# A change to a kernel

A Trainium2 kernel in raw Bass. Each change is traced through the code before it is run; then its result is given, and at the end why.

## The inputs

From the reference program:

~~~python
kernel_name = 'mk_decoder_preln_d1_seqx_r4_3bfc90'
~~~

The reference program's inputs, by name, type and shape:

~~~text
x: float32 [8, 256, 256]
ctx_1024: float32 [8, 256, 256]
L0_attn_in_proj_w: float32 [1160, 256]
L0_attn_conv_w: float32 [640, 4]
L0_attn_conv_b: float32 [640]
L0_attn_dt_bias: float32 [8]
L0_attn_A_log: float32 [8]
L0_attn_D: float32 [8]
L0_attn_ssm_norm_w: float32 [512]
L0_attn_out_proj_w: float32 [256, 512]
L0_attn_rms_w: float32 [256]
L0_attn_fc1_w: float32 [2048, 256]
L0_attn_fc2_w: float32 [256, 1024]
L0_xattn_igate_w: float32 [4, 768]
L0_xattn_igate_b: float32 [4]
L0_xattn_fgate_w: float32 [4, 768]
L0_xattn_fgate_b: float32 [4]
L0_xattn_out_w: float32 [256]
L0_ffn_w_gate: float32 [704, 256]
L0_ffn_w_up: float32 [704, 256]
L0_ffn_w_down: float32 [256, 704]
~~~

## The kernel

This version passes the check below. Parts that the changes do not touch are left out, as marked.

~~~python
from contextlib import ExitStack
import concourse.bass as bass
from concourse import mybir
F32 = mybir.dt.float32
I32 = mybir.dt.int32
BF16 = mybir.dt.bfloat16
ALU = mybir.AluOpType
ACT = mybir.ActivationFunctionType
AX = mybir.AxisListType
P = 128
B, S, D = 8, 256, 256
C = S // P
# ... lines 13 to 15 left out
NH, HD, NS = 8, 64, 64
CONV = 4
NCH = (DI + 2 * NS) // P
DIN = 2 * DI + 2 * NS + NH
# ... lines 20 to 38 left out
def middle(ap, n):
    return ap.unsqueeze(1).to_broadcast([ap.shape[0], n, ap.shape[1]])
# ... lines 41 to 59 left out
def build(nc, a, out):
    ctx = ExitStack()
    with ctx:
# ... lines 63 to 68 left out
        bank = [ps[:, k, :] for k in range(8)]
        m = Shared()
        m.nc, m.a, m.out, m.sb, m.plain, m.bank, m.ps = nc, a, out, sb, plain, bank, ps
# ... lines 72 to 80 left out
        m.head_c = sb("head_c", [P, 3, NH])
# ... lines 82 to 90 left out
        m.ident_h = sb("ident_h", [P, P], BF16)
        m.masked_h = sb("masked_h", [P, P], BF16)
# ... lines 93 to 95 left out
        def together(*parts):
            with ExitStack() as held, nc.Block() as m.block:
# ... lines 98 to 101 left out
        def allot_mamba(m):
            m.zs = sb("zs", [P, T, DI])
            m.xs = sb("xs", [P, T, DI])
            m.scores = sb("scores", [P, B, 3 * P])
            m.dt = sb("dt", [P, T, NH])
            m.da = sb("da", [P, T, NH])
            m.decay_to_end = sb("decay_to_end", [P, T, NH])
            m.decay_from_start = sb("decay_from_start", [P, T, NH])
# ... lines 110 to 115 left out
def softplus_finish(dve, done, exp_done, out, work, sign, before=2):
# ... lines 117 to 138 left out
class Quantiser:
    def __init__(self, dve, done, name, sb, width, lifted=None, small=None):
# ... lines 141 to 147 left out
        self.scale = small(f"{name}_scale", [P, self.nb])
        self.inv = small(f"{name}_inv", [P, self.nb])
    STEPS = 9
    STEPS_AWAY = 8
    def step(self, k, unit, x):
# ... lines 153 to 155 left out
        v, g, amax, scale, inv = self.v[:], self.g[:], self.amax[:], self.scale[:], self.inv[:]
        base = (self.STEPS_AWAY if away else self.STEPS) * unit
        if away and k == 5:
            return
        if k > 0 and not (away and k == 6):
            dve.wait_ge(done, base + (k if k <= 5 or not away else k - 1))
        if k == 0:
            dve.tensor_reduce(amax, blocks(x), AX.X, ALU.max, apply_absolute_value=True).then_inc(done, 1)
        elif k == 1:
            dve.tensor_scalar(scale, amax, 1.0 / 6.0, 1e-12, ALU.mult, ALU.max).then_inc(done, 1)
        elif k == 2:
            dve.reciprocal(inv, scale).then_inc(done, 1)
# ... lines 168 to 179 left out
        else:
            dve.scalar_tensor_tensor(blocks(x), blocks(v), -1.0, inner(scale, QB), ALU.mult, ALU.mult).then_inc(done, 1)
def masks(pool, m, filled, selected):
# ... lines 183 to 186 left out
    pool.memset(m.ident_h[:], 0.0)
    pool.memset(m.masked_h[:], 0.0)
# ... lines 189 to 191 left out
    def diagonal(t):
        return pool.affine_select(out=t, in_=t, pattern=[[-1, P]], compare_op=ALU.not_equal, fill=1.0,
                                  base=0, channel_multiplier=1)
    def not_after(t, fill):
        return pool.affine_select(out=t, in_=t, pattern=[[1, P]], compare_op=ALU.is_ge, fill=fill,
                                  base=0, channel_multiplier=-1)
    diagonal(m.ident[:]).then_inc(selected, 1)
    diagonal(m.ident_h[:])
    not_after(m.le[:], 0.0)
    not_after(m.masked_h[:], MASKED)
    pool.affine_select(out=m.gt[:], in_=m.gt[:], pattern=[[-1, P]], compare_op=ALU.is_gt, fill=0.0,
                       base=0, channel_multiplier=1).then_inc(selected, 1)
# ... lines 204 to 206 left out
def on(stage, unit, *args, n=B):
    if 0 <= unit < n:
        stage(unit, *args)
def program(m):
    nc, sb, bank, ps = m.nc, m.sb, m.bank, m.ps
# ... lines 212 to 223 left out
    heads = lambda ap: ap.rearrange("p (h c) -> p h c", h=NH)
    heads4 = lambda ap: ap.rearrange("p (h c) -> p h c", h=4)
# ... lines 226 to 229 left out
    e_own = sb("e_own", [P, NH * P])
    over_fold = carver(fold)
    e_conv = over_fold("e_conv", [P, NH * P])
    over_fold("conv_0_end", [P, NCH * S - NH * P])
# ... lines 234 to 236 left out
    e_w_in = over_fold("e_w_in", [P, C, NH * P])
    E = [[e_conv, e_own[:]], [e_w_in[:, 0, :], e_w_in[:, 1, :]]]
# ... lines 239 to 254 left out
    neg_a = sb("neg_a", [P, NH])
# ... lines 256 to 263 left out
    W = T * NH
# ... lines 265 to 272 left out
    rows_dram = nc.dram_tensor("segment_rows", (W, 6, P), BF16).ap()
    stationary = segs[:, 0:1024].bitcast(BF16).rearrange("p (r e) -> p r e", r=2)
    moving = segs[:, 1024:2048].bitcast(BF16).rearrange("p (r e) -> p r e", r=2)
    FLOOR, ON_GRID = -200.0, 1.5 * 2.0 ** 15
    ROWS_IN = 4 * 16
    over_z = carver(m.zs[:].rearrange("p t e -> p (t e)"))
    over_x = carver(m.xs[:].rearrange("p t e -> p (t e)"))
    over_u = carver(m.u_res[:].rearrange("p t e -> p (t e)"))
    over_g = carver(m.scores[:].rearrange("p b e -> p (b e)"))
    over_fold = carver(fold)
    over_xpad = carver(xpad_all)
    over_xF = carver(xF_all)
    over_segs = carver(segs)
    w_fc2 = over_z("w_fc2", [P, KM, D])
    ffn_w = over_z("ffn_w", [P, FFN_W])
    gate = over_x("gate", [P, 2, 2 * S])
    hid = over_x("hid", [P, 2, KM, S])
    q = over_x("q", [P, C, D])
    kT = over_x("kT", [P, 2, KD, S])
    v = over_x("v", [P, 2, C, XH * (XD + 1)])
    UNIT = FFN_W // B
    w_gu = over_fold("w_gu", [P, KD, 3 * GU_W])
    w_dn = over_fold("w_dn", [P, KF, D])
    k_mix = [over_fold("k_mix0", [P, KD, S])]
    gate_48 = over_u("gate_48", [3 * ROWS, S])
    lsp = [over_u(f"lsp{k}", [ROWS, S]) for k in range(5)]
    lf = over_u("lf", [ROWS, S])
    rows_of_ones = over_u("rows_of_ones", [ROWS, S])
    max_parts = over_u("max_parts", [ROWS, 3 * S // 2]).bitcast(BF16).rearrange("r (j t) -> r j t", j=3)
    cs, aT, top, nm, above = lsp
    w0 = [m.w_out[:].rearrange("p k (h t) -> p (k h) t", t=S), over_u("w0", [P, XH, S])]
    w1 = e_own[:].rearrange("p (r h t) -> p r h t", r=2, h=XH)
    k_mix.append(over_u("k_mix1", [P, KD, S]))
    max_dram = nc.dram_tensor("running_max", (2 * ROWS, 3, S), BF16).ap()
    rmax = bc[:].bitcast(BF16).rearrange("p (r e) -> p r e", r=2)
    h = over_g("h", [P, 2, C * XH, XD])
    sq = over_g("sq", [P, C * XH, XD])
    xf = over_g("xf", [P, 2, D])
    xT = over_g("xT", [P, 2, KD * P])
    y = over_g("y", [P, 2, D])
    hT = over_xpad("hT", [P, 2, KF, P])
    sg = over_xpad("sg", [P, 3 * GU])
    hf = over_xF("hf", [P, 2, KF * P])
    den = sb("den", [P, 2, C * XH])
    mu = sb("h_mean", [P, C * XH])
    var = sb("var", [P, 2, C * XH])
    rv = sb("rv", [P, 2, C * XH])
    f_st = sb("f_st", [P, 2, 6])
    f_mv = sb("f_mv", [P, 2, 2])
    f_ve = sb("f_ve", [P, 2, 1])
    f_rstd = sb("f_rstd", [P, 2, 1])
    f_shift = sb("f_shift", [P, 2, 1])
    by_chunk = lambda ap: ap.rearrange("p (c h) -> p c h", c=C)
    pieces3 = lambda ap: ap.rearrange("p (j n) -> p j n", j=3)
    s = m.plain(
# ... lines 328 to 334 stand in the diff
    x_in = [m.plain(f"x_in{b}")[f"x_in{b}"] for b in range(B)]
    rows_in = [m.plain(f"rows_in{r}")[f"rows_in{r}"] for r in range(2)]
    g = m.plain(
        "wq_step x_u k_in0 k_in1 fc1_ps gate_ready hid_ready fc2_ps x1_ready q_stats q_mv_ready q_ve_ready "
        "q_rstd_ready q_ready qT_ps qT_ready gates_ps gates_read gates_done ones_set ffn_w_in fc2_in w_turned w_saved "
        "chain_dve0 chain_dve1 chain_act0 chain_act1 tok_ps max_stored")
    chain_dve = (g["chain_dve0"], g["chain_dve1"])
    chain_act = (g["chain_act0"], g["chain_act1"])
    x = m.plain(
        "rmax_clear v_ones half_ps r_in0 r_in1 km_in0 km_in1 v_in0 v_in1 arg0_ps arg1_ps w0_exp w1_exp qk_ps w_ready "
        "num_ps post h_read c_ready sq_ready v_ready v_mean v_rstd hn_ready hn_scaled x2_ready")
    r_in, km_in, v_in = ((x[f"{n}0"], x[f"{n}1"]) for n in ("r_in", "km_in", "v_in"))
    f = m.plain(
        "f_stats f_mv_ready f_ve_ready f_rstd_ready f_shift_ready xf_norm xq_step xT_ps fxT_ready gu_ps sg_ready h_prod "
        "hq_step h_lifted x_lifted hT_ps hT_ready dn_ps y_ready y_out0 y_out1 pads_zero dn_zero")
    y_out = (f["y_out0"], f["y_out1"])
    k_in = (g["k_in0"], g["k_in1"])
    wq = Quantiser(nc.vector, g["wq_step"], "wq", over_z, UNIT)
    hq = Quantiser(nc.vector, f["hq_step"], "hq", over_segs, FF, f["h_lifted"])
    xq = Quantiser(nc.vector, f["xq_step"], "xq", over_xF, D, f["x_lifted"], over_segs)
    W_GROUPS = 9
    TAPS = [(m.conv_w, "conv_w"), (m.conv_b, "conv_b"), (m.head_c, "head_c")]
    LATER = [(m.norm_w, "norm_w"), (m.rms_w, "rms_w"), (m.w_out, "w_out"), (m.gate_w, "gate_w"),
             (m.gate_rows, "gate_rows"), (m.out_w, "out_w"), (m.w_fc1, "w_fc1")]
    XN_MOVES = 5
    MLP_SLOTS = 2 * B + 1
    arg1_bank = lambda b: bank[7] if b > 0 else bank[1]
    q_bank = lambda b: bank[6] if b < B - 1 else bank[0]
    x_bank = lambda t: bank[2] if t > 0 else bank[5]
    tok_at = lambda half: bank[5][:, 0:2 * C * ROWS] if half == 0 else bank[0][:, S + C * ROWS:S + 3 * C * ROWS]
    xn_bank = lambda b: bank[5] if b >= XN_MOVES else bank[7]
    ring = lambda n: (n + 1) % 2
    block = m.block
    @block.sync
    def _(sp):
        src = m.a["x"].rearrange("(t p) d -> p t d", p=P)
        for b in range(B):
            here = slice(C * b, C * (b + 1))
            sp.dma_start(m.x_res[:, here, :], src[:, here, :]).then_inc(x_in[b], 16)
            if b == 1:
                for kk in range(KD):
                    sp.dma_start(w_in[:, kk, :], m.a["w_in"][:, kk, :]).then_inc(s["w_in_in"], 16)
        for dst, name in LATER:
            sp.dma_start(dst[:], m.a[name]).then_inc(s["later_in"], 16)
        sp.wait_ge(s["pieces_ready"], 1)
        sp.dma_start(rows_dram, pieces.rearrange("p g k t -> p (g k) t")).then_inc(s["seg_stored"], 16)
        sp.wait_ge(s["segs_set"], 1)
        for n in range(T):
            r = n % 2
            after(sp, s["seg_ps"], 2 * (n - 1))
            for half in range(2):
                src = rows_dram[n * NH:(n + 1) * NH, 3 * half:3 * half + 3, :].rearrange("h k t -> k h t")
                to = 6 * half
                sp.dma_start(moving[to:to + 3, r, :].rearrange("k (h t) -> k h t", h=NH), src)\
                  .then_inc(rows_in[r], 16)
                sp.dma_start(stationary[to + 3:to + 6, r, :].rearrange("k (h t) -> k h t", h=NH), src)\
# ... lines 391 to 410 left out
                             m.a["ctx"][n * P:(n + 1) * P, :].rearrange("p (h e) -> p h e", h=XH))\
                  .then_inc(v_in[b % 2], 16)
        def store_max(half):
            sp.wait_ge(chain_dve[half], PARTS_AT)
            sp.dma_start(max_dram[half * ROWS:(half + 1) * ROWS], max_parts).then_inc(g["max_stored"], 16)
        def load_max(b):
            sp.wait_ge(g["max_stored"], 16 * (b // EARLY + 1))
            sp.wait_ge(x["rmax_clear"], 1)
            after(sp, x["arg1_ps"], b - 1)
            sp.dma_start(rmax[0:3, b % 2, :].rearrange("j (h t) -> j h t", h=XH),
                         max_dram[b * XH:(b + 1) * XH].rearrange("h j t -> j h t")).then_inc(r_in[b % 2], 16)
        def store(t):
            sp.wait_ge(f["y_ready"], t + 1)
            sp.dma_start(m.out[t], y[:, t % 2, :]).then_inc(y_out[t % 2], 16)
        load_gate_k(0)
        load_gate_k(1)
        load_k(0)
        load_v(0)
        load_v(1)
        for slot in range(SLOTS):
            if slot % 2 == 0:
                on(load_gate_k, slot // 2, n=B if slot >= 4 else 0)
            if slot == 8:
                load_k(1)
            for half in range(2):
                if slot == CHAIN[half] + 1:
                    store_max(half)
            if slot == CHAIN[0] + 1:
                load_max(0)
                load_max(1)
            ahead = slot - MIX - 1 + 2
            if ahead >= 2:
                on(load_k, ahead)
                on(load_v, ahead - 1 if ahead > 2 else B)
                on(load_max, ahead)
            on(store, slot - FWD - 5, n=T)
        for each in y_out:
            sp.wait_ge(each, 16 * (T // 2))
    @block.gpsimd
    def _(pool):
        pool.memset(ones, 1.0)
        masks(pool, m, s["filled"], s["selected"])
        def rstds(b):
            pool.wait_ge(s["ln_mv"], b + 1)
            pool.tensor_scalar(ve[:, b, :], mv[:, b, :, 1], LN_EPS, None, ALU.add).then_inc(s["ln_ve"], 1)
            pool.wait_ge(s["ln_ve"], b + 1)
            pool.tensor_tensor(rstd[:, b, :], ve[:, b, :], m.minus_half[:, 0:C], ALU.pow).then_inc(s["ln_rstd"], 1)
        def sum_weights():
            pool.wait_ge(s["later_in"], 16 * len(LATER))
            pool.memset(m.gate_pad[:], 0.0).then_inc(s["gate_clear"], 1)
            pool.wait_ge(s["gate_clear"], 1)
            for i, at in enumerate((12, 44)):
                cols = slice(i * XH, (i + 1) * XH)
                pool.tensor_copy(m.gate_pad[:, 0:KD, at:at + XH], m.gate_w[:, 0:KD, cols])
# ... lines 465 to 470 stand in the diff
                pool.wait_ge(s["xs_saved"], n + 1)
                pool.wait_ge(s["g_ps"], B)
                after(pool, s["yg_ready"], n - 1)
                pool.tensor_tensor(heads(dx[:, c, :]), heads(m.xs[:, n, :]), inner(m.head_c[:, 2, :], HD), ALU.mult)\
                    .then_inc(s["dx_ready"], 1)
        def norm_gate(b):
            pool.wait_ge(s["ms_ready"], C * (b + 1))
            pool.tensor_scalar(ms[:, b, :], ms[:, b, :], 1.0 / DI, LN_EPS, ALU.mult, ALU.add).then_inc(s["ms_mean"], 1)
            pool.wait_ge(s["ms_mean"], b + 1)
            pool.tensor_tensor(rs[:, b, :], ms[:, b, :], m.minus_half[:, 0:C], ALU.pow).then_inc(s["rs_ready"], 1)
        def norm_sum(b):
            pool.wait_ge(s["ms2_ready"], C * (b + 1))
            pool.tensor_scalar(ms2[:, b, :], ms2[:, b, :], 1.0 / D, LN_EPS, ALU.mult, ALU.add)\
                .then_inc(s["ms2_mean"], 1)
            pool.wait_ge(s["ms2_mean"], b + 1)
            pool.tensor_tensor(rs2[:, b, :], ms2[:, b, :], m.minus_half[:, 0:C], ALU.pow).then_inc(s["rs2_ready"], 1)
        def q_rstds(b):
            pool.wait_ge(g["q_mv_ready"], b + 1)
            pool.tensor_scalar(q_ve[:, b, :], q_mv[:, b, :, 1], LN_EPS, None, ALU.add).then_inc(g["q_ve_ready"], 1)
            pool.wait_ge(g["q_ve_ready"], b + 1)
            pool.tensor_tensor(q_rstd[:, b, :], q_ve[:, b, :], m.minus_half[:, 0:C], ALU.pow)\
                .then_inc(g["q_rstd_ready"], 1)
        def add_mamba(b):
            pool.wait_ge(s["u2_ready"], b + 1)
            here = slice(C * b, C * (b + 1))
            pool.tensor_tensor(m.x_res[:, here, :], m.x_res[:, here, :], m.u_res[:, here, :], ALU.add)\
                .then_inc(g["x_u"], 1)
        def clear_for_mixer():
            pool.wait_ge(s["ygT_ps"], T)
            pool.wait_ge(s["o_ps"], T)
            pool.memset(rmax, 0.0).then_inc(x["rmax_clear"], 1)
            pool.memset(v, 1.0).then_inc(x["v_ones"], 1)
            pool.memset(hf[:, :, 3 * GU:], 0.0).then_inc(f["pads_zero"], 1)
            pool.wait_ge(f["pads_zero"], 1)
        def clear_for_rest():
            pool.wait_ge(s["xnT_ps"], B)
            pool.wait_ge(g["q_rstd_ready"], 4)
            pool.memset(w_dn[FF - (KF - 1) * P:, KF - 1, :], 0.0).then_inc(f["dn_zero"], 1)
            pool.wait_ge(f["dn_zero"], 1)
            pool.wait_ge(g["x_u"], B)
            pool.wait_ge(s["xn_ready"], B)
            pool.memset(rows_of_ones, 1.0).then_inc(g["ones_set"], 1)
        def mix_rstds(b):
            p = b % 2
            pool.wait_ge(x["v_ready"], b + 1)
            after(pool, x["hn_ready"], b - 1)
            pool.tensor_scalar(var[:, p, :], var[:, p, :], 1.0 / XD, LN_EPS, ALU.mult, ALU.add).then_inc(x["v_mean"], 1)
            pool.wait_ge(x["v_mean"], b + 1)
            pool.tensor_tensor(rv[:, p, :], var[:, p, :], m.minus_half[:, 0:C * XH], ALU.pow).then_inc(x["v_rstd"], 1)
        def mix_residual(b):
            pool.wait_ge(x["hn_ready"], b + 1)
            rows = h[:, b % 2, :, :].rearrange("p (c h) e -> p c (h e)", c=C)
            pool.tensor_tensor(rows, rows, middle(m.out_w[:], C), ALU.mult).then_inc(x["hn_scaled"], 1)
            pool.wait_ge(x["hn_scaled"], b + 1)
            here = m.x_res[:, C * b:C * (b + 1), :]
            pool.tensor_tensor(here, here, rows, ALU.add).then_inc(x["x2_ready"], 1)
        def tile_rstd(t):
            p = t % 2
            pool.wait_ge(f["f_mv_ready"], t + 1)
            pool.tensor_scalar(f_ve[:, p, :], f_mv[:, p, 1:2], LN_EPS, None, ALU.add).then_inc(f["f_ve_ready"], 1)
            pool.wait_ge(f["f_ve_ready"], t + 1)
            pool.tensor_tensor(f_rstd[:, p, :], f_ve[:, p, :], m.minus_half[:, 0:1], ALU.pow)\
                .then_inc(f["f_rstd_ready"], 1)
            pool.wait_ge(f["f_rstd_ready"], t + 1)
            after(pool, f["xf_norm"], t - 1)
            pool.tensor_scalar(f_shift[:, p, :], f_mv[:, p, 0:1], f_rstd[:, p, :], -1.0, ALU.mult, ALU.mult)\
                .then_inc(f["f_shift_ready"], 1)
        for k in range(MLP):
            on(rstds, 2 * k)
# ... lines 540 to 545 stand in the diff
        for slot in range(SLOTS):
            j = slot // 2
            if slot % 2 == 0:
                on(norm_gate, MLP + j - SCAN - 2)
                on(norm_sum, MLP + j - SCAN - 4)
            else:
                on(q_rstds, j - 1)
            on(add_mamba, slot)
            if slot == 1:
                clear_for_mixer()
            if slot == 9:
                clear_for_rest()
            on(mix_rstds, slot - MIX - 3)
            on(mix_residual, slot - MIX - 3)
            on(tile_rstd, slot - FWD, n=T)
    @block.tensor
    def _(pe):
        def turn_u(b):
            pe.wait_ge(s["u_ready"], b + 1)
            after(pe, s["uT_ready"], b)
            for kk in range(KD):
                for c in range(C):
                    last = pe.transpose(bank[0][:, kk * S + c * P:kk * S + (c + 1) * P],
                                        m.u_res[:, C * b + c, kk * P:(kk + 1) * P], m.ident[:])
            last.then_inc(s["u_ps"], 1)
        def turned_u(b, kk):
            return m.xnT[:, b, kk * S:(kk + 1) * S]
        def time_steps(j):
            pe.wait_ge(s["w_in_in"], 16 * KD)
            pe.wait_ge(s["uT_ready"], 2 * j + 2)
            for n in range(4 * j, 4 * j + 4):
                for kk in range(KD):
                    last = pe.matmul(bank[7][:, n * NH:(n + 1) * NH],
                                     turned_u(n // C, kk)[:, (n % C) * P:(n % C + 1) * P],
                                     w_in[:, kk, DIN - NH:DIN], start=(kk == 0), stop=(kk == KD - 1))
            last.then_inc(s["dt_ps"], 1)
        def sum_steps():
            pe.wait_ge(s["da_ready"], 1)
            pe.wait_ge(s["selected"], 2)
            pe.matmul(bank[7][:, P:2 * P], m.gt[:], flat(m.da[:]), start=True, stop=True)
            pe.matmul(bank[7][:, 2 * P:3 * P], m.le[:], flat(m.da[:]), start=True, stop=True)
            pe.transpose(bank[7][:, 3 * P:4 * P], flat(m.da[:]), m.ident[:]).then_inc(s["da_ps"], 1)
        def channels(b, tiles):
            pe.wait_ge(s["w_in_in"], 16 * KD)
            pe.wait_ge(s["uT_ready"], b + 1)
            for k in tiles:
                n, ch = NCH * b + k, ORDER[k]
                after(pe, s["xpad_ready"], n - 1)
                w0 = DI + ch * P
                for kk in range(KD):
                    last = pe.matmul(bank[1 + n % 2][:, 0:S], w_in[:, kk, w0:w0 + P], turned_u(b, kk),
                                     start=(kk == 0), stop=(kk == KD - 1))
                last.then_inc(s["xbc_ps"], 1)
        def rows(b, c):
            after(pe, s["z_saved"], C * b + c - 1)
            for kk in range(KD):
                last = pe.matmul(bank[3 + c][:], turned_u(b, kk)[:, c * P:(c + 1) * P], w_in[:, kk, 0:DI],
                                 start=(kk == 0), stop=(kk == KD - 1))
            last.then_inc(s["z_ps"], 1)
        def score(b):
            pe.wait_ge(s["silu_ready"], NCH * b + 1)
            after(pe, s["g_saved"], b)
            p = b % 2
            pe.matmul(bank[6][:, 0:S], bF[:, p, 0:P], cF[:, p, :], start=True, stop=True)
            pe.matmul(bank[6][:, S:S + P], bF[:, p, P:S], cF[:, p, P:S], start=True,
                      stop=True).then_inc(s["g_ps"], 1)
        def turn_x(b, c):
            pe.wait_ge(s["silu_ready"], NCH * b + NCH)
            after(pe, s["xs_saved"], C * b + c)
            for k in range(DI // P):
                last = pe.transpose(bank[5][:, k * P:(k + 1) * P], xF[:, b % 2, k, c * P:(c + 1) * P], m.ident[:])
            last.then_inc(s["xsT_ps"], 1)
        def decays(b, c):
            n = C * b + c
            r = n % 2
            pe.wait_ge(rows_in[r], ROWS_IN * (n // 2 + 1))
            pe.wait_ge(s["xpad_ready"], NCH * B)
# ... lines 623 to 634 stand in the diff
            pe.wait_ge(s["m_ready"], n + 1)
            pe.wait_ge(s["dtx_ready"], b + 1)
            if c == 1:
                pe.wait_ge(s["z_saved"], T)
            after(pe, s["y_sum"], n - 1)
            for h in range(NH):
                last = pe.matmul(bank[2 + c][:, h * HD:(h + 1) * HD], E[p][c][:, h * P:(h + 1) * P],
                                 dtx[:, p, c, h * HD:(h + 1) * HD], start=True, stop=True)
            if c == 1:
                pe.wait_ge(s["edtx_ready"], b + 1)
                after(pe, s["off_ready"], b)
                last = pe.matmul(bank[4][:], m.scores[:, b, P:2 * P], edtx[:, p, :], start=True, stop=True)
            last.then_inc(s["y_ps"], 1)
        def turn(b, c):
            n = C * b + c
            pe.wait_ge(s["yg_ready"], n + 1)
            pe.wait_ge(s["xs_saved"], T)
            after(pe, s["ygT_ready"], n)
            for k in range(DI // P):
                last = pe.transpose(bank[5][:, k * P:(k + 1) * P], m.zs[:, n, k * P:(k + 1) * P], m.ident[:])
            last.then_inc(s["ygT_ps"], 1)
        def project_out(b, c):
            pe.wait_ge(s["weights_scaled"], 1)
            pe.wait_ge(s["g_saved"], B)
            pe.wait_ge(s["ygT_ready"], C * b + c + 1)
            after(pe, s["u2_ready"], b)
            for k in range(DI // P):
                last = pe.matmul(bank[6][:, c * D:(c + 1) * D], ygT[:, c, k * P:(k + 1) * P], m.w_out[:, k, :],
                                 start=(k == 0), stop=(k == DI // P - 1))
            last.then_inc(s["o_ps"], 1)
        def turn_xn(b):
            pe.wait_ge(s["xn_ready"], b + 1)
            pe.wait_ge(s["decays_kept"], 1)
            after(pe, s["xnT_ready"], b)
            if b >= XN_MOVES:
                pe.wait_ge(s["ygT_ready"], T)
            for kk in range(KD):
                for c in range(C):
                    last = pe.transpose(xn_bank(b)[:, kk * S + c * P:kk * S + (c + 1) * P],
                                        xn[:, c, kk * P:(kk + 1) * P], m.ident[:])
            last.then_inc(s["xnT_ps"], 1)
        def fc1(b, pair):
            n = PAIRS * b + pair
            r = ring(n)
            pe.wait_ge(s["xnT_ready"], b + 1)
            pe.wait_ge(s["later_in"], 16 * len(LATER))
            pe.wait_ge(s["seg_read"], 2 * T)
            pe.wait_ge(s["off_ready"], B)
            pe.wait_ge(s["y_sum"], T)
            after(pe, g["hid_ready"], n - 1)
            for to, base in ((3 * r, 0), (3 * r + 1, HM)):
                for i in range(2):
                    col = base + (2 * pair + i) * P
                    for kk in range(KD):
# ... lines 689 to 711 left out
        def gates(b):
# ... lines 713 to 718 left out
            for k in range(2 * KD):
                src = m.xnT[:, b, k * S:(k + 1) * S] if k < KD else kT[:, p, k - KD, :]
                last = pe.matmul(bank[7][0:3 * ROWS, 0:S], m.gate_pad[:, k, 12 - XH * i:12 - XH * i + 3 * ROWS], src,
                                 start=(i == 0 and k == 0), stop=(i == EARLY - 1 and k == 2 * KD - 1),
                                 skip_group_check=True)
# ... lines 724 to 757 left out
        def mix_args0(b):
# ... lines 759 to 766 left out
            for par in range(2):
                to = bank[5 + par].rearrange("p (k t) -> p k t", k=2)
                pe.matmul(to, m.minus_one[:], r[:, par], start=True, stop=False, skip_group_check=True)
                last = pe.matmul(to[:, :, 0:P], m.ident_h[:], middle(m.masked_h[:], 2), start=False, stop=True,
                                 skip_group_check=True)
            last.then_inc(x["arg0_ps"], 1)
        def mix_args1(b):
# ... lines 774 to 779 left out
            for par in range(2):
                pe.matmul(to[:, par * S:(par + 1) * S].rearrange("p (k t) -> p k t", k=2), m.minus_one[:],
                          r[:, par, :, P:S], start=(par == 0), stop=False, skip_group_check=True)
            pe.matmul(heads4(to), m.ident_h[:], middle(m.masked_h[:], XH), start=False, stop=True,
                      skip_group_check=True).then_inc(x["arg1_ps"], 1)
# ... lines 785 to 931 left out
    @block.scalar
    def _(act):
# ... lines 934 to 936 left out
        act.activation(neg_a[:], m.head_c[:, 1, :], ACT.Exp).then_inc(s["sp_exp"], 1)
        act.wait_ge(s["pads_clear"], 1)
        def turned(b):
            act.wait_ge(s["u_ps"], b + 1)
            act.activation(m.xnT[:, b, :], bank[0][:], ACT.Copy).then_inc(s["uT_ready"], 1)
        def step_exp():
            act.wait_ge(s["sp_dve"], 1)
            act.activation(work[1], work[0], ACT.Exp, scale=-1.0).then_inc(s["sp_act"], 1)
        def pad(b, k):
            n = NCH * b + k
            act.wait_ge(s["xbc_ps"], n + 1)
            after(act, s["conv_ready"], NCH * (b - 1))
            act.activation(xpad[:, b % 2, k, PAD:], bank[1 + n % 2][:, 0:S], ACT.Copy).then_inc(s["xpad_ready"], 1)
        def first_tap(b, k):
            n, ch = NCH * b + k, ORDER[k]
            act.wait_ge(s["xpad_ready"], n + 1)
            act.wait_ge(s["silu_ready"], NCH * (b - 1))
            act.activation(conv[:, b % 2, k, :], xpad[:, b % 2, k, 0:S], ACT.Copy, scale=m.conv_w[:, ch, 0:1])\
               .then_inc(s["tap_ready"], 1)
        def silu(b, k):
            p, ch = b % 2, ORDER[k]
            act.wait_ge(s["conv_ready"], NCH * b + k + 1)
            if k == 0:
                after(act, s["g_ps"], b - 1)
                act.activation(bF[:, p, :], conv[0:NS, p, k, :], ACT.Silu, bias=m.conv_b[0:NS, ch:ch + 1])
                act.activation(cF[:, p, :], conv[NS:P, p, k, :], ACT.Silu,
                               bias=m.conv_b[NS:P, ch:ch + 1]).then_inc(s["silu_ready"], 1)
            else:
                if k == 1:
                    after(act, s["xsT_ps"], C * (b - 1))
                act.activation(xF[:, p, ch, :], conv[:, p, k, :], ACT.Silu,
                               bias=m.conv_b[:, ch:ch + 1]).then_inc(s["silu_ready"], 1)
        def scale_weights():
            act.wait_ge(s["later_in"], 16 * len(LATER))
            for k in range(DI // P):
                last = act.activation(m.w_out[:, k, :], m.w_out[:, k, :], ACT.Copy, scale=m.norm_w[:, k:k + 1])
            last.then_inc(s["weights_scaled"], 1)
        def save_scores(b):
            act.wait_ge(s["g_ps"], b + 1)
            act.activation(m.scores[:, b, :], bank[6][:, 0:3 * P], ACT.Copy).then_inc(s["g_saved"], 1)
        def silu_z(b, c):
            act.wait_ge(s["z_ps"], C * b + c + 1)
            act.activation(m.zs[:, C * b + c, :], bank[3 + c][:], ACT.Silu).then_inc(s["z_saved"], 1)
        def save_x(b, c):
            act.wait_ge(s["xsT_ps"], C * b + c + 1)
            act.activation(m.xs[:, C * b + c, :], bank[5][:], ACT.Copy).then_inc(s["xs_saved"], 1)
        def ends():
            act.wait_ge(s["da_ps"], 1)
            act.wait_ge(s["pieces_ready"], 1)
            act.activation(flat(m.decay_to_end[:]), bank[7][:, P:2 * P], ACT.Exp)
            act.activation(flat(m.decay_from_start[:]), bank[7][:, 2 * P:3 * P], ACT.Exp)\
               .then_inc(s["decays_kept"], 1)
        def exps(b, c):
            n = C * b + c
            if b == 1:
                act.wait_ge(s["z_ps"], T)
# ... lines 993 to 1000 stand in the diff
            act.wait_ge(s["xsT_ps"], T)
            after(act, s["o_ps"], n - 1)
            act.activation(ygT[:, c, :], m.zs[:, n, :], ACT.Square, accum_out=ms[:, b, c:c + 1])\
               .then_inc(s["ms_ready"], 1)
        def turned_y(b, c):
            n = C * b + c
            act.wait_ge(s["ygT_ps"], n + 1)
            act.wait_ge(s["ms_ready"], n + 1)
            act.activation(ygT[:, c, :], bank[5][:], ACT.Copy).then_inc(s["ygT_ready"], 1)
        def squares2(b):
            act.wait_ge(s["u2_ready"], b + 1)
            for c in range(C):
                n = C * b + c
                after(act, s["ms2_ready"], n)
                act.activation(junk2, m.u_res[:, n, :], ACT.Square,
                               accum_out=ms2[:, b, c:c + 1]).then_inc(s["ms2_ready"], 1)
        def normed(b):
            act.wait_ge(s["rs2_ready"], b + 1)
            after(act, s["xnT_ps"], b)
            for c in range(C):
                last = act.activation(xn[:, c, :], m.u_res[:, C * b + c, :], ACT.Copy, scale=rs2[:, b, c:c + 1])
            last.then_inc(s["xn_ready"], 1)
        def turned_xn(b):
            act.wait_ge(s["xnT_ps"], b + 1)
            for kk in range(KD):
                cols = slice(kk * S, (kk + 1) * S)
                last = act.activation(m.xnT[:, b, cols], xn_bank(b)[:, cols], ACT.Copy, scale=m.rms_w[:, kk:kk + 1])
            last.then_inc(s["xnT_ready"], 1)
        def silu_gate(b, pair):
            n = PAIRS * b + pair
            r = ring(n)
            act.wait_ge(s["yg_ready"], T)
            act.wait_ge(g["fc1_ps"], n + 1)
            after(act, g["hid_ready"], n - 1)
            act.activation(gate[:, n % 2, :], bank[3 * r + 1][:], ACT.Silu).then_inc(g["gate_ready"], 1)
        def turned_q(b):
            act.wait_ge(g["qT_ps"], b + 1)
            act.activation(m.xnT[:, b, :], q_bank(b)[:], ACT.Copy).then_inc(g["qT_ready"], 1)
        def turned_weights(n):
            act.wait_ge(g["w_turned"], n + 1)
            if n < 6:
                at = 4 * P * (n // 2)
                w = min(4 * P, 3 * GU_W - at)
                last = act.activation(w_gu[:, n % 2, at:at + w], bank[5][:, 0:w], ACT.Copy)
            else:
                for k in range(2):
                    kk = 2 * (n - 6) + k
                    w = min(P, FF - kk * P)
                    last = act.activation(w_dn[0:w, kk, :], bank[5][0:w, k * D:(k + 1) * D], ACT.Copy)
            last.then_inc(g["w_saved"], 1)
        def chain_exp(half):
            act.wait_ge(chain_dve[half], 2)
            act.activation(lsp[1], lsp[0], ACT.Exp, scale=-1.0).then_inc(chain_act[half], 1)
        def chain_last_exp(half):
            act.wait_ge(chain_dve[half], NM_AT)
            act.activation(nm, nm, ACT.Exp, scale=-1.0).then_inc(chain_act[half], 1)
        def mix_exps(b):
# ... lines 1058 to 1065 left out
            for i in range(XH):
                src = bank[5 + i // 2][:, (i % 2) * S:(i % 2 + 1) * S]
                last = act.activation(w0[p][:, i, :], src, ACT.Exp, bias=bias(0, i))
            last.then_inc(x["w0_exp"], 1)
            act.wait_ge(x["arg1_ps"], b + 1)
            for i in range(XH):
                last = act.activation(w1[:, p, i, :], arg1_bank(b)[:, i * P:(i + 1) * P], ACT.Exp, bias=bias(1, i))
# ... lines 1073 to 1092 left out
        def lift_h(t):
            act.wait_ge(f["hq_step"], Quantiser.STEPS_AWAY * t + 5)
            act.activation(hq.g[:], hq.g[:], ACT.Relu, bias=m.grid_bias[:], scale=GRID).then_inc(f["h_lifted"], 1)
        def lift_x(t):
            act.wait_ge(f["xq_step"], Quantiser.STEPS_AWAY * t + 5)
            act.activation(xq.g[:], xq.g[:], ACT.Relu, bias=m.grid_bias[:], scale=GRID).then_inc(f["x_lifted"], 1)
        def norm_in(t):
# ... lines 1100 to 1102 left out
            act.activation(xf[:, p, :], m.x_res[:, t, :], ACT.Identity, bias=f_shift[:, p, :], scale=f_rstd[:, p, :])\
# ... lines 1104 to 1179 left out
    @block.vector
    def _(dve):
# ... lines 1182 to 1223 left out
        def soft_start():
            dve.wait_ge(s["dt_ps"], 4)
            dve.tensor_tensor(raw.rearrange("p (t h) -> p t h", h=NH),
                              bank[7][:, 0:W].rearrange("p (t h) -> p t h", h=NH),
                              middle(m.head_c[:, 0, :], T), ALU.add).then_inc(s["cs_step"], 1)
            dve.wait_ge(s["cs_step"], 1)
            softplus_start(dve, s["sp_dve"], raw, work, 1.0)
        def soft_rest():
            n = softplus_finish(dve, s["sp_dve"], s["sp_act"], flat(m.dt[:]), work, 1.0)
            dve.wait_ge(s["sp_exp"], 1)
            dve.tensor_scalar(neg_a[:], neg_a[:], -1.0, None, ALU.mult).then_inc(s["sp_dve"], 1)
            dve.wait_ge(s["sp_dve"], n + 1)
            dve.tensor_tensor(m.da[:], m.dt[:], middle(neg_a[:], T), ALU.mult).then_inc(s["da_ready"], 1)
        def pieces_of_sums():
            at = 1
            def step(ins):
                nonlocal at
                at += 1
                ins.then_inc(s["cs_step"], 1)
                dve.wait_ge(s["cs_step"], at)
            turned = bank[7][:, 3 * P:4 * P]
            shifted, grid, below = work[0], work[1], work[2]
            dve.wait_ge(s["da_ps"], 1)
            dve.wait_ge(s["filled"], 1)
            step(dve.tensor_scalar(shifted, turned, FLOOR, ON_GRID, ALU.max, ALU.add))
            step(dve.tensor_scalar(grid, shifted, ON_GRID, None, ALU.subtract))
            step(dve.scalar_tensor_tensor(below, turned, FLOOR, grid, ALU.max, ALU.subtract))
            dve.tensor_tensor_scan(both[:, 0, :], ones, grid, 0.0, ALU.mult, ALU.add)
            step(dve.tensor_tensor_scan(both[:, 1, :], ones, below, 0.0, ALU.mult, ALU.add))
            step(dve.tensor_copy(pieces[:, :, 0, :], both))
            step(dve.tensor_tensor(rest, both, pieces[:, :, 0, :], ALU.subtract))
            step(dve.tensor_copy(pieces[:, :, 1, :], rest))
            step(dve.tensor_tensor(rest, rest, pieces[:, :, 1, :], ALU.subtract))
            dve.tensor_copy(pieces[:, :, 2, :], rest).then_inc(s["pieces_ready"], 1)
        def set_segs():
            dve.wait_ge(s["seg_stored"], 16)
            dve.memset(stationary, 0.0)
            dve.memset(moving, -1.0).then_inc(s["segs_kept"], 1)
            dve.wait_ge(s["segs_kept"], 1)
            dve.memset(stationary[0:12, :, :], 1.0).then_inc(s["segs_set"], 1)
        def inputs(b):
            p = b % 2
            dve.wait_ge(s["xs_saved"], C * (b + 1))
            dve.wait_ge(s["xsT_ps"], C * (B - 1))
            dve.wait_ge(s["conv_ready"], NCH * B)
            after(dve, s["y_ps"], C * (b - 1))
            for c in range(C):
                last = dve.tensor_tensor(heads(dtx[:, p, c, :]), heads(m.xs[:, C * b + c, :]),
                                         inner(m.dt[:, C * b + c, :], HD), ALU.mult)
            last.then_inc(s["dtx_ready"], 1)
            dve.wait_ge(s["dtx_ready"], b + 1)
            dve.wait_ge(s["decays_kept"], 1)
            after(dve, s["yg_ready"], C * (b - 1))
            dve.tensor_tensor(heads(edtx[:, p, :]), heads(dtx[:, p, 0, :]),
# ... lines 1278 to 1288 stand in the diff
            dve.wait_ge(s["dx_ready"], n + 1)
            y = dx[:, c, :]
            if c == 1:
                carried = edtx[:, p, :]
                dve.tensor_tensor(heads(carried), heads(bank[4][:]), inner(m.decay_from_start[:, n, :], HD), ALU.mult)\
                   .then_inc(s["off_ready"], 1)
                dve.wait_ge(s["off_ready"], b + 1)
                dve.tensor_tensor(y, y, carried, ALU.add).then_inc(s["y_off"], 1)
                dve.wait_ge(s["y_off"], b + 1)
            dve.tensor_tensor(y, bank[2 + c][:], y, ALU.add).then_inc(s["y_sum"], 1)
            dve.wait_ge(s["y_sum"], n + 1)
            dve.wait_ge(s["z_saved"], n + 1)
            dve.tensor_tensor(m.zs[:, n, :], y, m.zs[:, n, :], ALU.mult).then_inc(s["yg_ready"], 1)
        def sums(b):
            dve.wait_ge(s["rs_ready"], b + 1)
            dve.wait_ge(s["o_ps"], C * (b + 1))
            for c in range(C):
                here = m.u_res[:, C * b + c, :]
                last = dve.scalar_tensor_tensor(here, bank[6][:, c * D:(c + 1) * D], rs[:, b, c:c + 1], here,
                                                ALU.mult, ALU.add)
            last.then_inc(s["u2_ready"], 1)
        def hidden(b, pair):
            p, n = b % 2, PAIRS * b + pair
            dve.wait_ge(g["gate_ready"], n + 1)
            if pair == 0:
                after(dve, g["fc2_ps"], C * (b - 1))
            dve.tensor_tensor(hid[:, p, 2 * pair:2 * pair + 2, :].rearrange("p k t -> p (k t)"),
                              bank[3 * ring(n)][:], gate[:, n % 2, :], ALU.mult).then_inc(g["hid_ready"], 1)
        def residual(b):
            dve.wait_ge(g["x_u"], b + 1)
            dve.wait_ge(g["fc2_ps"], C * (b + 1))
            for c in range(C):
                n = C * b + c
                dve.tensor_tensor(m.x_res[:, n, :], m.x_res[:, n, :], bank[2][:, c * D:(c + 1) * D], ALU.add)\
                   .then_inc(g["x1_ready"], 1)
            dve.wait_ge(g["x1_ready"], C * (b + 1))
            for c in range(C):
                last = dve.bn_stats(q_st[:, b, c, :], m.x_res[:, C * b + c, :])
            last.then_inc(g["q_stats"], 1)
            dve.wait_ge(g["q_stats"], b + 1)
            for c in range(C):
                last = dve.bn_aggr(q_mv[:, b, c, :], q_st[:, b, c, :])
            last.then_inc(g["q_mv_ready"], 1)
        def norm(b):
            dve.wait_ge(g["q_rstd_ready"], b + 1)
            after(dve, g["qT_ps"], b)
            for c in range(C):
                last = dve.tensor_scalar(q[:, c, :], m.x_res[:, C * b + c, :], q_mv[:, b, c, 0:1],
                                         q_rstd[:, b, c:c + 1], ALU.subtract, ALU.mult)
            last.then_inc(g["q_ready"], 1)
        def quantise(b, first, end):
            if first == 0:
                dve.wait_ge(g["ffn_w_in"], 16)
                after(dve, g["wq_step"], Quantiser.STEPS * b)
            for k in range(first, end):
# ... lines 1344 to 1398 left out
        def mix_normalise(b):
# ... lines 1400 to 1404 left out
            STEPS = 5
            base = STEPS * b
            dve.tensor_scalar(d, totals[:, :, :, XD], -1.0, None, ALU.mult).then_inc(x["post"], 1)
            dve.wait_ge(x["post"], base + 1)
            dve.tensor_tensor(d, totals[:, :, :, XD], d, ALU.max).then_inc(x["post"], 1)
            dve.wait_ge(x["post"], base + 2)
            dve.scalar_tensor_tensor(d, d, 1e-8, m.nm_tok[:, b // EARLY, :, i:i + XH], ALU.add, ALU.max)\
               .then_inc(x["post"], 1)
            dve.wait_ge(x["post"], base + 3)
            dve.reciprocal(den[:, p, :], den[:, p, :]).then_inc(x["post"], 1)
            dve.wait_ge(x["post"], base + 4)
# ... lines 1416 to 1422 left out
            dve.wait_ge(x["post"], base + 5)
# ... lines 1424 to 1585 left out
~~~

## The check

Each version is built for the chip and then run in the instruction-level simulator with its race detector on. The run must end, and the outputs must be finite and agree with the reference within bounds. A version can fail by a data race, a semaphore race, a deadlock, NaN or inf, wrong values, a read of memory that it has not written, or a refusal by the build. The simulator fills memory that was never written with NaN and refuses most reads of bytes that still belong to an earlier tile.

## Change 1, to the kernel above

~~~diff
--- before.py
+++ after.py
@@ -328,7 +328,7 @@
         "tap_ready filled selected pads_clear w_in_in taps_in later_in "
         "ln_stats ln_mv ln_ve ln_rstd u_ready u_ps uT_ready dt_ps sp_dve sp_act sp_exp da_ready da_ps cs_step "
         "pieces_ready segs_kept segs_set seg_stored decays_kept xbc_ps xpad_ready conv_step conv_ready silu_ready "
-        "xsT_ps xs_saved z_ps z_saved g_ps g_saved "
+        "xsT_ps xs_saved z_ps z_saved g_ps g_saved g_masked e_ready "
         "seg_ps seg_read m_ready dtx_ready edtx_ready y_ps dx_ready off_ready y_off y_sum yg_ready ms_ready ms_mean "
         "rs_ready ygT_ps ygT_ready o_ps u2_ready ms2_ready ms2_mean rs2_ready xn_ready xnT_ps xnT_ready "
         "weights_scaled gate_clear weights_summed")
@@ -465,6 +465,13 @@
                 last = pool.tensor_tensor(m.gate_pad[:, KD:, at:at + XH], m.gate_w[:, KD:2 * KD, cols],
                                           m.gate_w[:, 2 * KD:, cols], ALU.add)
             last.then_inc(s["weights_summed"], 1)
+        def mask_scores(b):
+            pool.wait_ge(s["g_saved"], b + 1)
+            for block in (0, 2):
+                tile = m.scores[:, b, block * P:(block + 1) * P]
+                last = pool.affine_select(out=tile, in_=tile, pattern=[[1, P]], compare_op=ALU.is_ge, fill=0.0,
+                                          base=0, channel_multiplier=-1)
+            last.then_inc(s["g_masked"], 1)
         def skips(b):
             for c in range(C):
                 n = C * b + c
@@ -540,6 +547,7 @@
             on(rstds, 2 * k + 1)
             if k == 4:
                 sum_weights()
+            on(mask_scores, k - 3)
             on(skips, k - SCAN - 1)
             on(norm_gate, k - SCAN - 2)
             on(norm_sum, k - SCAN - 4)
@@ -623,12 +631,10 @@
             pe.wait_ge(s["selected"], 2)
             for half in range(2):
                 after(pe, s["seg_read"], 2 * n + half - 1)
-                pe.matmul(heads4(bank[half]), m.ident_h[:], middle(m.masked_h[:], 4), start=True, stop=False,
-                          skip_group_check=True)
                 for h in range(4):
                     cols = slice((4 * half + h) * P, (4 * half + h + 1) * P)
                     last = pe.matmul(bank[half][:, h * P:(h + 1) * P], stationary[:, r, cols], moving[:, r, cols],
-                                     start=False, stop=(h == 3), skip_group_check=True)
+                                     start=True, stop=True)
                 last.then_inc(s["seg_ps"], 1)
         def mix(b, c):
             n, p = C * b + c, b % 2
@@ -993,8 +999,10 @@
             after(act, s["y_ps"], n - 3)
             for half in range(2):
                 act.wait_ge(s["seg_ps"], 2 * n + half + 1)
-                act.activation(E[b % 2][c][:, 512 * half:512 * (half + 1)], bank[half][:], ACT.Exp)\
+                act.activation(E[b % 2][c][:, 512 * half:512 * (half + 1)], bank[half][:], ACT.Relu, scale=-1.0)\
                    .then_inc(s["seg_read"], 1)
+            act.wait_ge(s["seg_read"], 2 * (n + 1))
+            act.activation(E[b % 2][c], E[b % 2][c], ACT.Exp, scale=-1.0).then_inc(s["e_ready"], 1)
         def squares(b, c):
             n = C * b + c
             act.wait_ge(s["yg_ready"], n + 1)
@@ -1278,11 +1286,11 @@
                               inner(m.decay_to_end[:, C * b, :], HD), ALU.mult).then_inc(s["edtx_ready"], 1)
         def weights(b, c):
             n = C * b + c
-            dve.wait_ge(s["seg_read"], 2 * (n + 1))
-            dve.wait_ge(s["g_saved"], b + 1)
-            mask = m.scores[:, b, 0:P] if c == 0 else m.scores[:, b, 2 * P:3 * P]
+            dve.wait_ge(s["e_ready"], n + 1)
+            dve.wait_ge(s["g_masked"], b + 1)
+            kept = m.scores[:, b, 0:P] if c == 0 else m.scores[:, b, 2 * P:3 * P]
             e = heads(E[b % 2][c])
-            dve.tensor_tensor(e, e, middle(mask, NH), ALU.mult).then_inc(s["m_ready"], 1)
+            dve.tensor_tensor(e, e, middle(kept, NH), ALU.mult).then_inc(s["m_ready"], 1)
         def outputs(b, c):
             n, p = C * b + c, b % 2
             dve.wait_ge(s["y_ps"], n + 1)
~~~

### Trace

1. Diff by hunk.
   - Names: semaphores `g_masked` and `e_ready` join `s`.
   - Pool: new `mask_scores(b)` selects in place on blocks 0 and 2 of `m.scores[:, b]`.
   - Pool schedule: `on(mask_scores, k - 3)` goes into the `MLP` loop, before `skips`.
   - PE `decays`: the `ident_h` x `masked_h` matmul into `bank[half]` goes; four matmuls of 128 columns each become `start=True, stop=True`.
   - ACT `exps`: Relu with scale -1 from PSUM into `E`, then an in-place Exp with scale -1 over [P, 1024], which increments `e_ready`.
   - DVE `weights`: waits on `e_ready` and `g_masked` instead of `seg_read` and `g_saved`.

2. Semaphore budget. The printed lists give 66 in `s` after the change, 8 `x_in`, 2 `rows_in`, 30 in `g`, 26 in `x` and 23 in `f`, which is 155. The Trainium skill's overview gives 256 per core. Any made in the left-out setup are unseen, but two more are a small growth. The loop name `block` is local to `mask_scores`, so the decorators still see `m.block`.

3. Is the mask oriented correctly? `score` computes `bF[:, p, 0:P]` transposed times `cF[:, p, :]`, so the partition is source s and the column is target t. Columns 0:128 are chunk 0 against itself, 128:256 are source chunk 0 against target chunk 1, and 256:384 are chunk 1 against itself. The select keeps `t - s >= 0`, the same form as `not_after`. At s=5, t=4 the value is -1, so 0 is filled; at s=t it stays. Blocks 0 and 2 are exactly the ones `weights` reads, and block 1, read whole by `mix`, stays unmasked as it must.

4. Is the arithmetic the same? Before, kept entries were exp(seg) and the others were suppressed by the added mask. Now E = exp(-relu(-seg)) = exp(min(seg, 0)). Kept entries have seg <= 0 because `da` is a positive step times a negative `neg_a`; rounding slightly above zero is clamped to 1. Excluded entries have positive seg, possibly in the thousands with steps bounded at -200; relu gives 0, exp gives 1, and the product with the zeroed score is 0. No infinity arises, which a plain Exp without the mask would have risked. A kept seg of -25600 gives exp = 0, finite.

5. PSUM flags. For half 0, h=0 writes columns 0:128, h=1 writes 128:256, and so on to 512. Each `start=True` clears written bits over the whole 2 KiB bank. Could that damage h=0's values? The Trainium skill's PSUM page says the bits are cleared and the data kept, and no later matmul accumulates on those columns. All 512 columns that ACT reads are written. Each group closes with `stop=True` before the next opens, so no two are open together.

6. Contraction contents. `stationary` is zeroed, its rows 0:12 set to 1 and then partly loaded; `moving` is -1 elsewhere. Partitions beyond 12 therefore contribute 0 x -1. The removed matmul did not initialise anything else that these reads need. `pe.wait_ge(s["selected"], 2)` stays, so the later `mix_args` uses of `ident_h` and `masked_h` keep that wait on the PE queue.

7. Bank reuse. PE waits `seg_read` at 2n + half - 1 before writing `bank[half]`. For n=1, half=0 this is 1, meaning the Relu of (0, half 0) has read bank 0; for half=1 it is 2. The Relu carries the increment that the Exp used to carry and is the only bank reader in `exps`, so the count still means what it meant. The last trip, n=15, needs 30 for half 1, and `fc1` still reaches 2T = 32.

8. The in-place Exp on ACT reads what two Relus wrote. Is program order relied upon? No: `act.wait_ge(s["seg_read"], 2 * (n + 1))` follows, giving 2 at n=0, 16 at n=7 and 32 at n=15. Both increments have then fired on completion. Only ACT increments `seg_read`, so no foreign increment can meet that wait.

9. Overwrite of E. At n=4, `E[0][0]` is reused. The wait on `y_ps` is n-3 = 1, so the mix of n=0 has finished reading it. At n=15 it is 12, covering n=11. That same mix waited `m_ready`, so the DVE multiply had finished too. The second ACT pass comes after this wait, and DVE waits `e_ready >= n+1`, one increment per (b, c). The first DVE touch of E therefore follows the Exp.

10. Scores, writer and readers. ACT saves all 384 columns and increments `g_saved`; Pool waits b+1. Two selects on disjoint columns follow, and only the second increments `g_masked`. Does its increment cover the first? The Trainium skill's GPSIMD page says that each core finishes its share of N before N+1 and that an instruction completes when all eight cores have drained their writes, so the second's completion implies the first's. Neither select reads the other's bytes, and each core works on its own partitions. DVE then waits b+1: 1, 4 and 8 at b = 0, 3 and 7.

11. PE reads block 1 in `mix`, and the direct DVE wait on `g_saved` is gone. The chain is `m_ready` after `g_masked` after `g_saved`, so the ACT save still precedes it. Pool never touches block 1. Later tiles carved from `m.scores` (`h`, `xf`, `y`) have their first writers mostly left out; every select precedes the `m_ready` of its batch and so the later `y_sum` and `yg_ready` counts.

12. Deadlock. Pool calls `mask_scores(0)` at k=3, after `rstds(6)` and `rstds(7)`, so the first normalisations are not held back. It waits for a score that depends on convolution and projection, neither of which waits on `sum_weights` in the printed code. Mask(1) stands after `sum_weights` at k=4, which waits only for loads.

13. Circle through `skips`? `skips(b)` runs at k = b+SCAN+1. For n=2b+1 it needs `yg_ready` 2b, outputs through batch b-1, whose mask ran at k = b+2. `norm_gate(b)` at k = b+SCAN+2 needs mask(b) at k = b+3. Both hold for SCAN >= 1. The value is left out, but `decays` waits for `xpad_ready` NCH*B, every channel of all eight batches, which points to a large SCAN. `skips` appears only in this loop and must reach b=7, so MLP >= SCAN+9; mask(7) needs MLP >= 11, met for SCAN >= 2.

14. Operand rules. `affine_select` is on SBUF fp32, so Pool touches no PSUM. Relu reads PSUM and writes SBUF, the Exp is SBUF to SBUF, and shapes are [P, 512] and [P, 1024]. The multiply keeps [P, 8, 128] against a broadcast [P, 128]. Relu sits in every table set by the Trainium skill's ScalarE page, so no missing table results.

15. Weighing. No fault was found. The riskiest new access is the Pool select writing `m.scores` between ACT's save and DVE's read; `pool.wait_ge(s["g_saved"], b + 1)` and `dve.wait_ge(s["g_masked"], b + 1)` close it. What remains is the unseen SCAN and MLP and the left-out instruction streams. The forecast is a pass.

Verdict before the run: it passes the check (chance of passing: 92 in 100).

### Result

The version passed the check.

## Why change 1 passed

A near version produced NaN or inf:

~~~text
NonfiniteError: dt.float32@ps_set:[[4096, 128], [1, 512]]_acted has 8128 nonfinite elements, 12.40234375%
~~~

From that version to this one:

~~~diff
--- before.py
+++ after.py
@@ -329,5 +329,5 @@
         "ln_stats ln_mv ln_ve ln_rstd u_ready u_ps uT_ready dt_ps sp_dve sp_act sp_exp da_ready da_ps cs_step "
         "pieces_ready segs_kept segs_set seg_stored decays_kept xbc_ps xpad_ready conv_step conv_ready silu_ready "
-        "xsT_ps xs_saved z_ps z_saved g_ps g_saved g_masked "
+        "xsT_ps xs_saved z_ps z_saved g_ps g_saved g_masked e_ready "
         "seg_ps seg_read m_ready dtx_ready edtx_ready y_ps dx_ready off_ready y_off y_sum yg_ready ms_ready ms_mean "
         "rs_ready ygT_ps ygT_ready o_ps u2_ready ms2_ready ms2_mean rs2_ready xn_ready xnT_ps xnT_ready "
@@ -1000,6 +1000,8 @@
             for half in range(2):
                 act.wait_ge(s["seg_ps"], 2 * n + half + 1)
-                act.activation(E[b % 2][c][:, 512 * half:512 * (half + 1)], bank[half][:], ACT.Exp)\
+                act.activation(E[b % 2][c][:, 512 * half:512 * (half + 1)], bank[half][:], ACT.Relu, scale=-1.0)\
                    .then_inc(s["seg_read"], 1)
+            act.wait_ge(s["seg_read"], 2 * (n + 1))
+            act.activation(E[b % 2][c], E[b % 2][c], ACT.Exp, scale=-1.0).then_inc(s["e_ready"], 1)
         def squares(b, c):
             n = C * b + c
@@ -1285,9 +1287,9 @@
         def weights(b, c):
             n = C * b + c
-            dve.wait_ge(s["seg_read"], 2 * (n + 1))
+            dve.wait_ge(s["e_ready"], n + 1)
             dve.wait_ge(s["g_masked"], b + 1)
             kept = m.scores[:, b, 0:P] if c == 0 else m.scores[:, b, 2 * P:3 * P]
             e = heads(E[b % 2][c])
-            dve.scalar_tensor_tensor(e, e, 1.0, middle(kept, NH), ALU.min, ALU.mult).then_inc(s["m_ready"], 1)
+            dve.tensor_tensor(e, e, middle(kept, NH), ALU.mult).then_inc(s["m_ready"], 1)
         def outputs(b, c):
             n, p = C * b + c, b % 2
~~~

With `m.ident_h` times `m.masked_h` gone from `decays`, the excluded triangle of each head's block reaches ACT as a positive sum. The line that keeps it finite is `bank[half][:], ACT.Relu, scale=-1.0`, followed by `ACT.Exp, scale=-1.0`: together they give exp(min(seg, 0)), at most 1. `mask_scores` then turns those entries into 0 in the DVE product.

The near version applied `ACT.Exp` directly to the bank and clamped only later, with `ALU.min` in `weights`. Its message names an activation result over 128 x 512 elements. The 8128 bad ones are 128 x 127 / 2, the strict triangle of one 128 x 128 block; 8128 / 65536 is 12.40234375%. Likely one of the four heads in that half overflowed across its whole excluded triangle. The check refused the Exp output before the DVE minimum could matter.

The deciding rule, from the message, is that a nonfinite activation result fails even if later code would clamp it. In the original kernel the added `m.masked_h` protected the Exp. The new in-place Exp is ordered by `act.wait_ge(s["seg_read"], 2 * (n + 1))`, and its DVE reader by `dve.wait_ge(s["e_ready"], n + 1)`.

On a chip. No chip run of this version is shown, and a pass in the simulator leaves that open.

The trace in hindsight. The forecast was right. Step 4 decided it, naming the infinity "which a plain Exp without the mask would have risked".

Step 4's "A kept seg of -25600" is false: a kept pair spans at most 127 steps, so the bound is 127 x -200 = -25400; exp is still 0.

Step 12 says of `sum_weights` "which waits only for loads": it also waits `gate_clear`, met by Pool's own memset.

The semaphore total of 155 recounts correctly. Steps 7 and 9 rest on `after`, whose body is left out, and step 13 on the unprinted SCAN and MLP. The pass settles the doubt over the Pool schedule for this build and simulation.

To carry over. When an additive mask before an exponential is replaced by a multiplicative mask after it, check that the excluded arguments are bounded before the exponential, because a later minimum does not undo a nonfinite result that the check has already seen.
